# A change to a kernel

A Trainium2 kernel in raw Bass. Each change is traced through the code before it is run; then its result is given, and at the end why.

## The inputs

From the reference program:

~~~python
kernel_name = 'mk_cond_seq_d4_seqx_r4_55b397'
~~~

The reference program's inputs, by name, type and shape:

~~~text
x: float32 [2, 1024, 256]
cond_256: float32 [2, 64]
L0_cond_attn_gamma_w: float32 [256, 64]
L0_cond_attn_beta_w: float32 [256, 64]
L0_cond_W_q: float32 [256, 256]
L0_cond_W_k: float32 [256, 256]
L0_cond_W_v: float32 [256, 256]
L0_cond_W_o: float32 [256, 256]
L0_cond_attn_alpha_w: float32 [256, 64]
L0_cond_ffn_gamma_w: float32 [256, 64]
L0_cond_ffn_beta_w: float32 [256, 64]
L0_cond_gate_w: float32 [1024, 256]
L0_cond_hidden_w: float32 [1024, 256]
L0_cond_out_w: float32 [256, 1024]
L0_cond_out_b: float32 [256]
L0_cond_ffn_alpha_w: float32 [256, 64]
L1_cond_weight: float32 [256]
L1_cond_bias: float32 [256]
L1_cond_lin_w: float32 [256, 64]
L1_cond_lin_b: float32 [256]
L2_cond_norm_w: float32 [256, 64]
L2_cond_up_w: float32 [2048, 256]
L2_cond_down_w: float32 [256, 1024]
L3_cond_Wd: float32 [128, 256]
L3_cond_bd: float32 [128]
L3_cond_Wu: float32 [256, 128]
L3_cond_bu: float32 [256]
L3_cond_Wdd: float32 [32768, 64]
L3_cond_bdd: float32 [32768]
L3_cond_Wdu: float32 [32768, 64]
L3_cond_bdu: float32 [32768]
~~~

## The kernel

This version passes the check below. Parts that the changes do not touch are left out, as marked.

~~~python
from contextlib import ExitStack
import concourse.bass as bass
from concourse import mybir
F32 = mybir.dt.float32
F32R = mybir.dt.float32r
BF16 = mybir.dt.bfloat16
ALU = mybir.AluOpType
ACT = mybir.ActivationFunctionType
AX = mybir.AxisListType
B, S, D = 2, 1024, 256
T = B * S
P = 128
KD = D // P
CH = 512
NCH = T // CH
HEADS, HD = 16, 16
JH = 4
NQ = HEADS // JH
QUADS = B * NQ
NCOND = 64
HID = 1024
NJ = HID // P
BN = 128
KT = S // P
ROWS = 6 * HD
MROWS = ROWS + 3
SCALE = (HEADS / D) ** 0.5
STEPS = 2 * KT
MAXTILES = JH * KT * 2
RING = 3
UCOLS = (2 * KD * HID + NJ * D) // QUADS
HGROUPS = 16
GW = 4 * CH
MAGIC = 12582912.0
AG, AB, AA, FG, FB, FA, NRM, LIN = range(8)
V_OUTB, V_W, V_B, V_LINB, V_BU, V_BD = range(6)
Q_PARTS, K_PARTS = (0, 1, 2, 0, 1, 0), (0, 0, 0, 1, 1, 2)
def pieces(c, groups):
    return [[(kind, c) for kind in group.split()] for group in groups.split(",")]
def normalise(c):
    return pieces(c, "N1,N2,N3,W W1,W2,W3,S S1,S2,S3,S4")
def layer_norm(c):
    return pieces(c, "M2,M3,V V1,V2,V3,V4,R R1,R2,R3,R4")
def adapter(c):
    return pieces(c, "X1,X2,L L1 L2,Y Y1")
def gated_slots(c):
    slots = []
    for j in range(NJ + 2):
        slots.append([st for st, there in ((("G", c, j), j < NJ),
                                           (("H", c, j - 1), 1 <= j <= NJ),
                                           (("O", c, j - 2), j >= 2)) if there])
    slots[-1] += [("E", c), ("E1", c), ("M", c), ("M1", c)]
    return slots
def up_slots(c):
    slots = []
    tiles = CH // P
    for t in range(tiles + 2):
        slots.append(([("U", c, t, 0)] if t < tiles else [])
                     + ([("Z", c, t - 3)] if t >= 3 else [])
                     + ([("T", c, t - 2)] if t >= 2 else []))
        slots.append(([("U", c, t, 1), ("Q", c, t)] if t < tiles else [])
                     + ([("D", c, t - 2)] if t >= 2 else []))
    slots.append([("Z", c, tiles - 1)])
    return slots
def weave(slots, chain):
    out, n = [], 0
    for i, slot in enumerate(slots):
        out += slot
        while n < len(chain) * (i + 1) // len(slots):
            out += chain[n]
            n += 1
    return out
def schedule():
    tiles = CH // P
    out = sum(normalise(0), [])
    trail = []
    for c in range(NCH):
        slots = gated_slots(c)
        for i, step in enumerate(trail):
            slots[i] += step
        if c == 0:
            out += weave(slots, normalise(1))
            continue
        out += weave(slots, layer_norm(c - 1))
        up = up_slots(c - 1)
        trail = up[2 * tiles:]
        chain = adapter(c - 2) if c >= 2 else []
        chain += normalise(c + 1) if c + 1 < NCH else layer_norm(c)
        out += weave(up[:2 * tiles], chain)
    up = up_slots(NCH - 1)
    for i, step in enumerate(trail):
        up[i] += step
    out += weave(up[:len(trail)], [])
    out += weave(up[len(trail):], adapter(NCH - 2))
    return out + sum(adapter(NCH - 1), [])
def build(nc, x_in, cond_in, condw_in, vecs_in, w1_in, wo_in, ffn_in, up_in, down_in,
          hyp_in, wd_in, bdd_in, wu_in, bdu_in, ident_in, out):
    ctx = ExitStack()
    with ctx:
        origin = -(-nc.sbuf_base // 32) * 32
        cursor = [origin]
        def place(name, shape, dtype):
            size = 2 if dtype == BF16 else 4
            for n in shape[1:]:
                size *= n
            at = cursor[0]
            cursor[0] += -(-size // 32) * 32
            assert cursor[0] <= nc.sbuf_usable_end, (name, cursor[0])
            return nc.alloc_sbuf_tensor_at(name, list(shape), dtype, offset=at)
        def sem(name):
            return ctx.enter_context(nc.semaphore(name))
# ... lines 112 to 185 left out
        up_hi = place("up_hi", [P, KD, 2 * HID], F32R)
        up_lo = place("up_lo", [P, KD, 2 * HID], F32R)
        sq = place("sq", [P, KD, CH], F32)
        sqs = place("sqs", [P, CH], F32)
        std = place("std", [P, CH], F32)
        xn = place("xn", [P, KD, CH], F32)
        h2_hi = place("h2_hi", [P, KD, CH], F32R)
        h2_lo = place("h2_lo", [P, KD, CH], F32R)
        act_sb = place("act_sb", [P, 2, CH], F32)
        gf = place("gf", [P, 2, CH], F32)
        g_hi = place("g_hi", [P, 3, CH], F32R)
        g_lo = place("g_lo", [P, 3, CH], F32R)
        h3_hi = place("h3_hi", [P, KD, CH], F32R)
        h3_lo = place("h3_lo", [P, KD, CH], F32R)
        ht = place("ht", [P, 2, HID], F32)
        amax = place("amax", [P, 4, 4], F32)
        qb = place("qb", [P, 2, HID], BF16)
# ... lines 203 to 208 left out
        ps = ctx.enter_context(nc.psum_tensor("ps", [P, 8, CH], F32))
        d_qk = nc.dram_tensor("d_qk", (2, 3, QUADS, JH * HD, S), BF16).ap()
        d_o = nc.dram_tensor("d_o", (QUADS, JH * HD, S), F32).ap()
        d_l = nc.dram_tensor("d_l", (QUADS, JH * HD, S), F32).ap()
        d_hyp = nc.dram_tensor("d_hyp", (2 * B, HGROUPS * GW), F32).ap()
        def cs(c):
            return slice(c * CH, (c + 1) * CH)
        def three(pe, dst, pairs, start=True, stop=True):
            n = len(pairs)
            for i, (w_hi, w_lo, x_hi, x_lo) in enumerate(pairs):
                nc.tensor.matmul(dst, w_hi, x_hi, start=start and i == 0, stop=False)
                nc.tensor.matmul(dst, w_lo, x_hi, start=False, stop=False)
                last = nc.tensor.matmul(dst, w_hi, x_lo, start=False, stop=stop and i == n - 1)
            return last
# ... lines 223 to 238 left out
        with nc.Block() as block:
            @block.sync
            def _(sp):
# ... lines 242 to 259 left out
                for par in range(2):
                    sp.wait_ge(parts_stored[par], 16 * 4 * NCH // 2)
                sp.wait_ge(w1_loaded, 32)
                sp.wait_ge(ident_loaded, 16)
# ... lines 264 to 289 left out
                def square(c):
                    act.wait_ge(x_loaded[c], 16)
                    if c >= 2:
                        act.wait_ge(sqs1_done, c - 1)
                    nc.scalar.activation(sq1[:, c % 2], x_t[:, :, cs(c)],
                                         ACT.Square).then_inc(sq1_done, 1)
# ... lines 296 to 316 left out
                def mid(c, m):
                    act.wait_ge(rem_done, 4 * c + m + 1)
                    nc.scalar.copy(parts[:, c % 2, m, 1, :], rem[:, m, :]).then_inc(qk_mid, 1)
# ... lines 320 to 333 left out
            def _(dve):
                def sum_squares(c):
                    dve.wait_ge(sq1_done, c + 1)
                    if c >= 2:
                        dve.wait_ge(stat1_ready, c - 1)
                    nc.vector.tensor_tensor(sqs1[:, c % 2], sq1[:, c % 2, 0], sq1[:, c % 2, 1],
                                            ALU.add).then_inc(sqs1_done, 1)
# ... lines 341 to 346 left out
                for c in range(NCH):
                    b = c // 2
                    dve.wait_ge(std1_done, c + 1)
                    nc.vector.reciprocal(rstd1[:, c % 2], std1[:, c % 2]).then_inc(rstd1_done, 1)
                    dve.wait_ge(rstd1_done, c + 1)
                    if c >= 2:
# ... lines 353 to 366 left out
                def ternary():
                    dve.wait_ge(down_loaded, 16)
                    nc.vector.tensor_reduce(wmean[:, 0:1], down_raw[:].rearrange("p j d -> p (j d)"),
                                            axis=AX.X, op=ALU.add,
                                            apply_absolute_value=True).then_inc(wsum_done, 1)
                    dve.wait_ge(wsum_ready, 1)
                    nc.vector.tensor_scalar(wmean[:, 1:2], ps[:, 6, 0:1], 1.0 / HID, 1e-5,
# ... lines 374 to 479 left out
        CLOSE = STEPS - 4
        AHEAD = MAXTILES - CLOSE * 4
        GEN = (2, 9)
        ST_BANK, AV_BANK, HYP_BANK, MAX_BANK = 0, 4, 5, 6
        STACK_INC = 16 * 2 * len(Q_PARTS)
        def stack(buf, slot, rows, at, width):
            if isinstance(slot, int):
                return buf[0:rows, slot, at:at + width]
            flat = buf[0:rows].rearrange("p r c -> p (r c)")
            return flat[:, bass.ds(slot * (JH * S) + at, width)]
        with nc.Block() as block:
# ... lines 491 to 505 left out
                def load_neg(quad, slot):
                    for g in range(3):
                        flat = q_st[ROWS + g:ROWS + g + 1].rearrange("p r c -> p (r c)")
                        dst = (flat[:, slot * JH * S:(slot + 1) * JH * S] if isinstance(slot, int)
                               else flat[:, bass.ds(slot * (JH * S), JH * S)])
                        sp.dma_start(dst.rearrange("o (r q) -> o r q", q=P),
                                     max_parts[:, g, :]).then_inc(neg_loaded, 16)
                def load_group(group, gi):
                    src = (hyp_in[:, group * GW:(group + 1) * GW] if isinstance(group, int)
                           else hyp_in[:, bass.ds(group * GW, GW)])
                    sp.dma_start(hyp_w[:, gi], src).then_inc(hyp_loaded[gi], 16)
                def store_group(i, gi):
                    sp.wait_ge(hyp_out, 2 * i + gi + 2)
                    for j in range(4):
                        col = (2 * i + gi) * GW + j * CH
                        dst = (d_hyp[:, col:col + CH] if isinstance(i, int)
                               else d_hyp[:, bass.ds(col, CH)])
                        sp.dma_start(dst, hyp_sb[32 * j:32 * j + 2 * B, gi, :]).then_inc(
                            hyp_stored[gi], 16)
                def load_unit(i):
                    src = (ffn_in[:, i * UCOLS:(i + 1) * UCOLS] if isinstance(i, int)
                           else ffn_in[:, bass.ds(i * UCOLS, UCOLS)])
                    sp.dma_start(unit_raw[:], src).then_inc(unit_loaded, 16)
                def store_av(i, c):
                    sp.wait_ge(av_out, 2 * i + c + 2)
                    for j in range(JH):
                        for dram, row in ((d_o, 32 * j), (d_l, 32 * j + HD)):
                            if isinstance(i, int):
                                dst = dram[i, HD * j:HD * (j + 1), cs(c)]
                            else:
                                dst = dram[bass.ds(i, 1), HD * j:HD * (j + 1), cs(c)].rearrange(
                                    "i p t -> (i p) t")
                            sp.dma_start(dst, av_sb[row:row + HD, c, :]).then_inc(
                                av_stored[c], 16)
# ... lines 540 to 623 left out
                def exponentials(i, s):
                    g = i * STEPS + s
                    act.wait_ge(av_done, g + 1)
                    for pair in range(2):
                        act.wait_ge(st_ready, 2 * g + pair + 1)
                        nc.scalar.activation(probs[:, s % 2, 2 * pair:2 * pair + 2, :],
                                             ps[:, ST_BANK + 2 * pair:ST_BANK + 2 * pair + 2, :],
                                             ACT.Exp, scale=SCALE).then_inc(exp_done, 1)
                def sums_out(i, c):
                    act.wait_ge(av_done, i * STEPS + (KT * (c + 1) + 2))
                    act.wait_ge(av_stored[c], i * 128 + 16)
                    nc.scalar.copy(av_sb[:, c, :], ps[:, AV_BANK, :]).then_inc(av_out, 1)
                def generated_out(i, gi):
                    act.wait_ge(hyp_ready, 2 * i + gi + 1)
                    act.wait_ge(hyp_stored[gi], i * 64 + 16)
                    nc.scalar.copy(hyp_sb[:, gi, :], ps[:, HYP_BANK, :]).then_inc(hyp_out, 1)
                def quad_exps(i, last):
                    for s in range(STEPS):
                        if s + 1 < STEPS:
                            exponentials(i, s + 1)
                        elif not last:
                            exponentials(i + 1, 0)
                        if s % KT == KT - 1:
                            sums_out(i, s // KT)
                        if s - 2 in GEN:
                            generated_out(i, s // KT)
# ... lines 650 to 657 left out
            def _(dve):
                def maxima(quad, n0, n1):
                    for n in range(n0, n1):
                        dve.wait_ge(max_ready, quad * MAXTILES + n + 1)
                        nc.vector.reduce_max(tile_max[:, n:n + 1], ps[:, MAX_BANK + n % 2, :],
                                             AX.X).then_inc(max_done, 1)
# ... lines 664 to 713 left out
                for gen, _, _, hi, _ in jobs:
                    nc.vector.tensor_copy(hi, gen).then_inc(gen_step, 1)
                dve.wait_ge(gen_step, 12)
                for gen, _, _, hi, lo in jobs:
# ... lines 718 to 720 left out
            def _(pe):
                def max_tile(quad, slot, n):
                    j, qt_, half = n // (2 * KT), n // 2 % KT, n % 2
                    if not isinstance(quad, int) or quad * MAXTILES + n >= 2:
                        pe.wait_ge(max_done, quad * MAXTILES + (n - 1))
                    nc.tensor.matmul(ps[:, MAX_BANK + n % 2, :],
                                     stack(q_st, slot, ROWS, j * S + qt_ * P, P),
                                     stack(k_st, slot, ROWS, j * S + half * CH, CH),
                                     start=True, stop=True).then_inc(max_ready, 1)
                def transpose_maxima(quad):
                    pe.wait_ge(neg_ready, quad + 1)
                    if not isinstance(quad, int) or quad > 0:
                        pe.wait_ge(hyp_out, 2 * quad + 1)
                    nc.tensor.transpose(ps[:, HYP_BANK, 0:P], neg_max[:],
                                        ident32[:]).then_inc(neg_t_ready, 1)
                def scores(i, slot, s, pair):
                    c, kt = s // KT, s % KT
                    pe.wait_ge(exp_done, (i * STEPS + s) * 2 + (pair + 1))
                    for j in (2 * pair, 2 * pair + 1):
                        last = nc.tensor.matmul(
                            ps[:, ST_BANK + j, :],
                            stack(k_st, slot, MROWS, j * S + kt * P, P),
                            stack(q_st, slot, MROWS, j * S + c * CH, CH),
                            start=True, stop=True)
                    last.then_inc(st_ready, 1)
                def values(i, s, half):
                    c, kt = s // KT, s % KT
# ... lines 748 to 753 left out
                    if half == 0:
                        if s in (0, 2):
                            pe.wait_ge(v_staged, 2 * i + (1 if s == 0 else 2))
                        if kt == 0:
                            pe.wait_ge(av_out, 2 * i + (c + 1))
# ... lines 759 to 763 left out
                    if half == 1 or whole:
                        last.then_inc(av_done, 1)
                def generate(i, gi):
                    pe.wait_ge(hyp_loaded[gi], 16 * i + 16)
                    pe.wait_ge(hyp_out, 2 * i + (gi + 1))
                    if gi == 0:
                        pe.wait_ge(neg_split, 4 * i + 4)
                    for j in range(4):
                        last = nc.tensor.matmul(ps[32 * j:32 * j + 32, HYP_BANK, :], hyp_c[:],
                                                hyp_w[:, gi, j * CH:(j + 1) * CH],
                                                start=True, stop=True)
                    last.then_inc(hyp_ready, 1)
                def quad_products(i, tiles_of):
                    cur = i % RING
# ... lines 778 to 820 left out
        steps = schedule()
# ... lines 822 to 824 left out
        sq_done, sqs_done, stat_ready = sem("sq_done"), sem("sqs_done"), sem("stat_ready")
        std_done, rstd_done, scaled_done = sem("std_done"), sem("rstd_done"), sem("scaled_done")
        hf_done, n_hi_done, n_lo_done = sem("hf_done"), sem("n_hi_done"), sem("n_lo_done")
        g_ready, silu_done, gf_done = sem("g_ready"), sem("silu_done"), sem("gf_done")
# ... lines 829 to 831 left out
        u_ready, gelu_done, ht_done = sem("u_ready"), sem("gelu_done"), sem("ht_done")
# ... lines 833 to 839 left out
        up_loaded = [sem("up_loaded0"), sem("up_loaded1")]
        def nth(kinds):
            return {st: n for n, st in enumerate(s for s in steps if s[0] in kinds)}
        stat_n = nth(("S", "M", "V", "R"))
        root_n = nth(("S", "V", "R"))
        norm_n = nth(("S", "R"))
        pair_n = nth(("G", "U"))
        o4_n = nth(("N2", "X1"))
        def tile_no(c, t):
            return (CH // P) * c + t
        def pair_free(st):
            if st[0] == "G":
                return gf_done, NJ * st[1] + st[2] + 1
            return ht_done, 2 * tile_no(st[1], st[2]) + st[3] + 1
        pair_steps = list(pair_n)
        misc = []
        for st in steps:
            kind, c = st[0], st[1]
            tn = tile_no(c, st[2]) if kind in ("T", "D", "Z") else 0
# ... lines 859 to 868 left out
        misc_at = {(st, f): n for n, (st, f, _) in enumerate(misc)}
        def misc_bank(st, f=0):
            return 6 + misc_at[st, f] % 2
        def o4_read(n):
            kind, c = list(o4_n)[n]
            return (w_ready, 2 * c + 2) if kind == "N2" else (l1_ready, c + 1)
        def sq_read(n):
            st = list(root_n)[n]
            return (n_lo_done, 2 * norm_n[st] + 2) if st in norm_n else (sqs_done, stat_n[st] + 1)
        with nc.Block() as block:
            @block.sync
            def _(sp):
                def load_chunk(c):
                    if c:
                        sp.wait_ge(o4_lo_done, o4_n["N2", c - 1] + 1)
                    b, half = c // 2, c % 2
                    for k in range(KD):
                        for dst, dram in ((o_c, d_o), (l_c, d_l)):
                            rows = dram[b * NQ + 2 * k:b * NQ + 2 * k + 2, :, cs(half)]
                            sp.dma_start(dst[:, k, :], rows.rearrange("i r t -> (i r) t")).then_inc(
                                ol_loaded, 16)
# ... lines 890 to 908 left out
                for f in range(KD):
                    sp.wait_ge(out_stored[f], 16 * NCH)
            @block.gpsimd
            def _(pool):
                for u in range(8):
                    k, q = u // 4, u % 4
                    pool.wait_ge(up_loaded[u % 2], 16 * (u // 2 + 1))
                    nc.gpsimd.tensor_copy(up_hi[:, k, q * CH:(q + 1) * CH],
                                          up_raw[:, u % 2]).then_inc(up_hi_done, 1)
                    pool.wait_ge(up_hi_done, u + 1)
                    nc.gpsimd.tensor_tensor(up_lo[:, k, q * CH:(q + 1) * CH], up_raw[:, u % 2],
                                            up_hi[:, k, q * CH:(q + 1) * CH].bitcast(F32),
                                            ALU.subtract).then_inc(up_lo_done, 1)
            @block.scalar
            def _(act):
                def square(st_next):
                    n = root_n[st_next]
                    if n:
                        act.wait_ge(*sq_read(n - 1))
                    nc.scalar.activation(sq[:], x_t[:, :, cs(st_next[1])],
                                         ACT.Square).then_inc(sq_done, 1)
                def free_act_sb(st):
                    u = pair_n[st]
                    if u >= 2:
                        act.wait_ge(*pair_free(pair_steps[u - 2]))
                    return act_sb[:, u % 2], ps[:, 2 * (u % 2) + (st[0] == "U"), :]
                for st in steps:
# ... lines 936 to 950 left out
                    elif kind == "M2":
                        act.wait_ge(xc_done, c + 1)
                        square(("V", c))
                    elif kind == "V3":
                        act.wait_ge(x3_done, 2 * c + 2)
                        square(("R", c))
                    elif kind in ("S1", "V1", "R1"):
                        stat = (kind[0], c)
                        act.wait_ge(stat_ready, stat_n[stat] + 1)
                        if root_n[stat]:
                            act.wait_ge(scaled_done, root_n[stat])
                        e = 1 if kind == "V1" else 0
                        nc.scalar.activation(std[:], ps[:, misc_bank(stat), :], ACT.Sqrt,
                                             bias=eps[:, e:e + 1]).then_inc(std_done, 1)
                    elif kind in ("S3", "R3"):
                        act.wait_ge(scaled_done, root_n[kind[0], c] + 1)
                        if c:
                            act.wait_ge(*((g_ready, NJ * c) if kind == "S3" else
                                          (u_ready, 2 * tile_no(c, 0))))
                        for k in range(KD):
                            if kind == "S3":
                                nc.scalar.activation(
                                    h2_hi[:, k], xn[:, k], ACT.Identity,
                                    bias=cv[:, FB, k, b:b + 1],
                                    scale=cv[:, FG, k, b:b + 1]).then_inc(n_hi_done, 1)
                            else:
                                nc.scalar.activation(
                                    h3_hi[:, k], xn[:, k], ACT.Identity,
                                    scale=norm_s[:, k, b:b + 1]).then_inc(n_hi_done, 1)
                    elif kind == "G":
                        n = NJ * c + st[2]
                        dst, src = free_act_sb(st)
                        act.wait_ge(g_ready, n + 1)
                        nc.scalar.activation(dst, src, ACT.Silu).then_inc(silu_done, 1)
                    elif kind == "H":
# ... lines 986 to 990 left out
                    elif kind == "E":
                        act.wait_ge(out_ready, NJ * c + NJ)
                        if c:
                            act.wait_ge(x2_done, 2 * c)
# ... lines 995 to 1000 left out
                    elif kind == "U":
                        n = 2 * tile_no(c, st[2]) + st[3]
                        dst, src = free_act_sb(st)
                        act.wait_ge(u_ready, n + 1)
                        nc.scalar.activation(dst, src, ACT.Gelu).then_inc(gelu_done, 1)
                    elif kind == "T":
# ... lines 1007 to 1027 left out
            def _(dve):
                def sum_squares(st_next):
                    dve.wait_ge(sq_done, root_n[st_next] + 1)
                    dve.wait_ge(stat_ready, stat_n[st_next]) if stat_n[st_next] else None
                    nc.vector.tensor_tensor(sqs[:], sq[:, 0], sq[:, 1],
                                            ALU.add).then_inc(sqs_done, 1)
                def scaled(stat, dst):
                    n = root_n[stat]
                    dve.wait_ge(std_done, n + 1)
                    nc.vector.reciprocal(std[:], std[:]).then_inc(rstd_done, 1)
                    dve.wait_ge(rstd_done, n + 1)
                    nc.vector.tensor_tensor(dst, x_t[:, :, cs(stat[1])],
                                            std[:].unsqueeze(1).broadcast_to([P, KD, CH]),
                                            ALU.mult).then_inc(scaled_done, 1)
                    dve.wait_ge(scaled_done, n + 1)
                for st in steps:
# ... lines 1044 to 1046 left out
                    if kind == "N1":
                        dve.wait_ge(ol_loaded, 64 * c + 64)
                        nc.vector.reciprocal(l_c[:], l_c[:]).then_inc(linv_done, 1)
                        dve.wait_ge(linv_done, c + 1)
                        nc.vector.tensor_tensor(o_c[:], o_c[:], l_c[:],
                                                ALU.mult).then_inc(onorm_done, 1)
                    elif kind == "N3":
                        dve.wait_ge(onorm_done, c + 1)
                        dve.wait_ge(o4_hi_done, o4_n["N2", c] + 1)
                        nc.vector.tensor_tensor(o4_lo[:], o_c[:], o4_hi[:].bitcast(F32),
                                                ALU.subtract).then_inc(o4_lo_done, 1)
                    elif kind == "X2":
                        dve.wait_ge(o4_hi_done, o4_n["X1", c] + 1)
                        nc.vector.tensor_tensor(o4_lo[:], xc, o4_hi[:].bitcast(F32),
                                                ALU.subtract).then_inc(o4_lo_done, 1)
# ... lines 1062 to 1068 left out
                        sum_squares(("S", c))
                    elif kind == "M3":
                        sum_squares(("V", c))
                    elif kind == "V4":
                        sum_squares(("R", c))
                    elif kind == "M1":
                        dve.wait_ge(stat_ready, stat_n["M", c] + 1)
                        nc.vector.tensor_tensor(
                            xc, xc,
                            ps[:, misc_bank(("M", c)), :].unsqueeze(1).broadcast_to([P, KD, CH]),
                            ALU.subtract).then_inc(xc_done, 1)
                    elif kind == "V2":
                        scaled(("V", c), xc)
                        for k in range(KD):
                            nc.vector.tensor_scalar(xc[:, k], xc[:, k], ln_scale[:, k:k + 1],
                                                    ln_bias[:, k, b:b + 1], ALU.mult,
                                                    ALU.add).then_inc(x3_done, 1)
                    elif kind in ("S2", "R2"):
                        n = norm_n[kind[0], c]
                        if n:
                            dve.wait_ge(n_hi_done, 2 * n)
                        scaled((kind[0], c), xn[:])
                        for k in range(KD):
                            if kind == "S2":
                                nc.vector.tensor_scalar(sq[:, k], xn[:, k],
                                                        cv[:, FG, k, b:b + 1],
                                                        cv[:, FB, k, b:b + 1], ALU.mult,
                                                        ALU.add).then_inc(hf_done, 1)
                            else:
                                nc.vector.tensor_scalar(sq[:, k], xn[:, k],
                                                        norm_s[:, k, b:b + 1], None,
                                                        ALU.mult).then_inc(hf_done, 1)
                    elif kind in ("S4", "R4"):
                        n = norm_n[kind[0], c]
                        hi, lo = (h2_hi, h2_lo) if kind == "S4" else (h3_hi, h3_lo)
                        for k in range(KD):
                            dve.wait_ge(hf_done, 2 * n + k + 1)
                            dve.wait_ge(n_hi_done, 2 * n + k + 1)
                            nc.vector.tensor_tensor(lo[:, k], sq[:, k], hi[:, k].bitcast(F32),
                                                    ALU.subtract).then_inc(n_lo_done, 1)
                    elif kind == "G":
                        n = NJ * c + st[2]
# ... lines 1111 to 1123 left out
                    elif kind == "E1":
                        for f in range(KD):
                            dve.wait_ge(y_out, 2 * c + f + 1)
                            nc.vector.tensor_tensor(xc[:, f], xc[:, f], y_sb[:, f],
                                                    ALU.add).then_inc(x2_done, 1)
                        dve.wait_ge(x2_done, 2 * c + 2)
                        dve.wait_ge(stat_ready, stat_n["M", c])
                        nc.vector.tensor_tensor(sqs[:], xc[:, 0], xc[:, 1],
                                                ALU.add).then_inc(sqs_done, 1)
                    elif kind == "U":
# ... lines 1134 to 1139 left out
                    elif kind == "Q":
# ... lines 1141 to 1146 left out
                        nc.vector.tensor_reduce(a[:, 0:1], h, axis=AX.X, op=ALU.max,
                                                apply_absolute_value=True).then_inc(q_step, 1)
                        dve.wait_ge(q_step, 7 * n + 1)
                        nc.vector.tensor_scalar(a[:, 1:2], a[:, 0:1], 1e-5, None,
                                                ALU.max).then_inc(q_step, 1)
                        dve.wait_ge(q_step, 7 * n + 2)
                        nc.vector.reciprocal(a[:, 2:3], a[:, 1:2]).then_inc(q_step, 1)
                        nc.vector.tensor_scalar(a[:, 3:4], a[:, 1:2], wmean[:, 1:2], 1.0 / 127.0,
                                                ALU.mult, ALU.mult).then_inc(q_step, 1)
# ... lines 1156 to 1179 left out
                        nc.vector.tensor_scalar(dnf[:], ps[:, misc_bank(("L", c)), :],
                                                vecs[:, V_BD, 0:1], 0.0, ALU.add,
                                                ALU.max).then_inc(dnf_done, 1)
# ... lines 1183 to 1194 left out
            def _(pe):
                def take_misc(st, f=0):
                    n = misc_at[st, f]
                    if n >= 2:
                        pe.wait_ge(*misc[n - 2][2])
                    return ps[:, misc_bank(st, f), :]
                def take_pair(st):
                    u = pair_n[st]
                    if u >= 2:
                        pe.wait_ge(*pair_free(pair_steps[u - 2]))
                    return ps[:, 2 * (u % 2), :], ps[:, 2 * (u % 2) + 1, :]
                for st in steps:
                    kind, c = st[0], st[1]
                    b = c // 2
                    if kind == "W":
                        pe.wait_ge(o4_hi_done, o4_n["N2", c] + 1)
                        pe.wait_ge(o4_lo_done, o4_n["N2", c] + 1)
                        for f in range(KD):
                            fs = slice(f * P, (f + 1) * P)
# ... lines 1214 to 1216 left out
                    elif kind in ("S", "M", "V", "R"):
                        dst = take_misc(st)
                        pe.wait_ge(sqs_done, stat_n[st] + 1)
                        nc.tensor.matmul(dst, mean_w[:], sqs[:], start=True,
                                         stop=True).then_inc(stat_ready, 1)
                    elif kind == "G":
                        j = st[2]
                        banks = take_pair(st)
                        if j == 0:
                            pe.wait_ge(n_hi_done, 2 * norm_n["S", c] + 2)
                            pe.wait_ge(n_lo_done, 2 * norm_n["S", c] + 2)
                        for which in range(2):
                            pairs = []
                            for k in range(KD):
                                at = k * 2 * HID + which * HID + j * P
                                pairs.append((ffn_hi[:, at:at + P], ffn_lo[:, at:at + P],
                                              h2_hi[:, k], h2_lo[:, k]))
                            last = three(pe, banks[which], pairs)
                        last.then_inc(g_ready, 1)
                    elif kind == "O":
                        j = st[2]
# ... lines 1238 to 1242 left out
                        for f in range(KD):
                            at = KD * 2 * HID + j * D + f * P
                            last = three(pe, ps[:, 4 + f, :], [
                                (ffn_hi[:, at:at + P], ffn_lo[:, at:at + P], g_hi[:, n % 3],
                                 g_lo[:, n % 3])], start=j == 0, stop=j == NJ - 1)
                        last.then_inc(out_ready, 1)
                    elif kind == "U":
                        t, jj = st[2], st[3]
                        if (t, jj) == (0, 0):
                            pe.wait_ge(n_hi_done, 2 * norm_n["R", c] + 2)
                            pe.wait_ge(n_lo_done, 2 * norm_n["R", c] + 2)
                            if c == 0:
                                pe.wait_ge(up_lo_done, 8)
                        banks = take_pair(st)
                        ts = slice(t * P, (t + 1) * P)
                        for which in range(2):
                            us = slice(which * HID + jj * CH, which * HID + (jj + 1) * CH)
                            last = three(pe, banks[which], [
                                (h3_hi[:, k, ts], h3_lo[:, k, ts], up_hi[:, k, us],
                                 up_lo[:, k, us]) for k in range(KD)])
                        last.then_inc(u_ready, 1)
                    elif kind == "T":
                        n = tile_no(c, st[2])
                        dst = take_misc(st).bitcast(BF16)
                        pe.wait_ge(qb_done, n + 1)
                        for j in range(NJ):
                            last = nc.tensor.transpose(dst[:, j * P:(j + 1) * P],
                                                       qb[:, n % 2, j * P:(j + 1) * P], ident16[:])
                        last.then_inc(t_ready, 1)
                    elif kind == "D":
                        n = tile_no(c, st[2])
                        dst = take_misc(st)
                        pe.wait_ge(qt_done, n + 1)
                        for j in range(NJ):
                            last = nc.tensor.matmul(dst[:, 0:D], qt[:, j], tern[:, j],
                                                    start=j == 0, stop=j == NJ - 1)
                        last.then_inc(d_ready, 1)
                    elif kind == "Z":
                        n = tile_no(c, st[2])
                        dst = take_misc(st)
                        pe.wait_ge(y_done, n + 1)
                        for k in range(KD):
                            last = nc.tensor.transpose(dst[:, k * P:(k + 1) * P],
                                                       ytok[:, n % 2, k * P:(k + 1) * P],
                                                       ident32[:])
                        last.then_inc(z_ready, 1)
                    elif kind == "L":
                        dst = take_misc(st)
                        pe.wait_ge(o4_hi_done, o4_n["X1", c] + 1)
                        pe.wait_ge(o4_lo_done, o4_n["X1", c] + 1)
                        three(pe, dst, [(wd_hi[:, b, k], wd_lo[:, b, k], o4_hi[:, k], o4_lo[:, k])
                                        for k in range(KD)]).then_inc(l1_ready, 1)
# ... lines 1295 to 1308 left out
    def halves(a):
        return np.ascontiguousarray(a.reshape(KD, P, -1).transpose(1, 0, 2))
    def quads(w):
        return w.reshape(NQ, JH, HD, D).transpose(0, 2, 1, 3).reshape(D, D)
# ... lines 1313 to 1317 left out
    tiles = L0_cond_out_w.T.reshape(NJ, P, D).transpose(1, 0, 2).reshape(P, NJ * D)
# ... lines 1319 to 1339 left out
def kernel(**inputs):
# ... lines 1341 to 1345 left out
    for name, a in laid_out(**{k: np.asarray(v) for k, v in inputs.items()}).items():
        a = np.ascontiguousarray(a)
        arrays[f"in_{name}"] = a
        args.append(nc.dram_tensor(f"in_{name}", a.shape, mybir.dt.from_np(a.dtype),
                                   kind="ExternalInput").ap())
    y = nc.dram_tensor("out_y", (D, T), F32, kind="ExternalOutput").ap()
# ... lines 1352 to 1355 left out
~~~

## The check

Each version is built for the chip and then run in the instruction-level simulator with its race detector on. The run must end, and the outputs must be finite and agree with the reference within bounds. A version can fail by a data race, a semaphore race, a deadlock, NaN or inf, wrong values, a read of memory that it has not written, or a refusal by the build. The simulator fills memory that was never written with NaN and refuses most reads of bytes that still belong to an earlier tile.

## Change 1, to the kernel above

~~~diff
--- before.py
+++ after.py
@@ -35,64 +35,46 @@
 AG, AB, AA, FG, FB, FA, NRM, LIN = range(8)
 V_OUTB, V_W, V_B, V_LINB, V_BU, V_BD = range(6)
 Q_PARTS, K_PARTS = (0, 1, 2, 0, 1, 0), (0, 0, 0, 1, 1, 2)
-def pieces(c, groups):
-    return [[(kind, c) for kind in group.split()] for group in groups.split(",")]
-def normalise(c):
-    return pieces(c, "N1,N2,N3,W W1,W2,W3,S S1,S2,S3,S4")
-def layer_norm(c):
-    return pieces(c, "M2,M3,V V1,V2,V3,V4,R R1,R2,R3,R4")
-def adapter(c):
-    return pieces(c, "X1,X2,L L1 L2,Y Y1")
-def gated_slots(c):
-    slots = []
-    for j in range(NJ + 2):
-        slots.append([st for st, there in ((("G", c, j), j < NJ),
-                                           (("H", c, j - 1), 1 <= j <= NJ),
-                                           (("O", c, j - 2), j >= 2)) if there])
-    slots[-1] += [("E", c), ("E1", c), ("M", c), ("M1", c)]
-    return slots
-def up_slots(c):
-    slots = []
-    tiles = CH // P
-    for t in range(tiles + 2):
-        slots.append(([("U", c, t, 0)] if t < tiles else [])
-                     + ([("Z", c, t - 3)] if t >= 3 else [])
-                     + ([("T", c, t - 2)] if t >= 2 else []))
-        slots.append(([("U", c, t, 1), ("Q", c, t)] if t < tiles else [])
-                     + ([("D", c, t - 2)] if t >= 2 else []))
-    slots.append([("Z", c, tiles - 1)])
-    return slots
-def weave(slots, chain):
-    out, n = [], 0
-    for i, slot in enumerate(slots):
-        out += slot
-        while n < len(chain) * (i + 1) // len(slots):
-            out += chain[n]
-            n += 1
-    return out
+NORM = ("N1", "N2", "N3", "W W1", "W2", "W3", "S S1", "S2", "S3", "S4", "S5")
+NORM_AT = (0, 0, 1, 2, 2, 3, 4, 4, 5, 5, 6)
+LAYER = ("E2", "M M1", "M2", "M3", "V V1", "V2", "V3", "V4", "V5", "R R1", "R2", "R3", "R4", "R5")
+LAYER_AT = (-1, 0, 0, 0, 1, 2, 2, 3, 3, 4, 4, 5, 5, 6)
+ADAPTER = ("X1", "X2", "L L1 L2", "Y Y1")
+ADAPTER_AT = (1, 1, 2, 3)
+ORDER = (("G", 0), ("G", 1), ("G", 2), ("U", 0), ("G", 3), ("U", 1), ("U", 2), ("U", 3))
 def schedule():
     tiles = CH // P
-    out = sum(normalise(0), [])
-    trail = []
+    first = {part: NJ * n for n, part in enumerate(ORDER)}
+    slots = [(kind, c, *((j,) if kind == "G" else (j // 2, j % 2)))
+             for kind, c in ORDER for j in range(NJ)]
+    behind = [[] for _ in range(len(slots) + NJ)]
+    def chain(c, begin, kinds, places):
+        for group, at in zip(kinds, places):
+            behind[min(begin + at, len(behind) - 1)] += [(kind, c) for kind in group.split()]
     for c in range(NCH):
-        slots = gated_slots(c)
-        for i, step in enumerate(trail):
-            slots[i] += step
-        if c == 0:
-            out += weave(slots, normalise(1))
-            continue
-        out += weave(slots, layer_norm(c - 1))
-        up = up_slots(c - 1)
-        trail = up[2 * tiles:]
-        chain = adapter(c - 2) if c >= 2 else []
-        chain += normalise(c + 1) if c + 1 < NCH else layer_norm(c)
-        out += weave(up[:2 * tiles], chain)
-    up = up_slots(NCH - 1)
-    for i, step in enumerate(trail):
-        up[i] += step
-    out += weave(up[:len(trail)], [])
-    out += weave(up[len(trail):], adapter(NCH - 2))
-    return out + sum(adapter(NCH - 1), [])
+        for t in range(tiles):
+            s = first["U", c] + 2 * t + 1
+            behind[s].append(("Q", c, t))
+            for kind, lag in (("T", 3), ("D", 4), ("Z", 5)):
+                behind[s + lag].append((kind, c, t))
+    for c in range(NCH):
+        for j in range(NJ):
+            s = first["G", c] + j
+            behind[s + 1].append(("H", c, j))
+            behind[s + 2].append(("O", c, j))
+        behind[s + 2] += [("E", c), ("E1", c)]
+    for c in range(1, NCH):
+        chain(c, first["G", c] - NJ, NORM, NORM_AT)
+    for c in range(NCH):
+        chain(c, first["U", c] - NJ, LAYER, LAYER_AT)
+    for c in range(NCH):
+        chain(c, first["U", c] + 2 * tiles + 4, ADAPTER, ADAPTER_AT)
+    out = [(kind, 0) for kind in " ".join(NORM).split()]
+    for n, steps in enumerate(behind):
+        if n < len(slots):
+            out.append(slots[n])
+        out += steps
+    return out
 def build(nc, x_in, cond_in, condw_in, vecs_in, w1_in, wo_in, ffn_in, up_in, down_in,
           hyp_in, wd_in, bdd_in, wu_in, bdu_in, ident_in, out):
     ctx = ExitStack()
@@ -189,14 +171,12 @@
         sqs = place("sqs", [P, CH], F32)
         std = place("std", [P, CH], F32)
         xn = place("xn", [P, KD, CH], F32)
-        h2_hi = place("h2_hi", [P, KD, CH], F32R)
-        h2_lo = place("h2_lo", [P, KD, CH], F32R)
+        n_hi = place("n_hi", [P, 2, KD, CH], F32R)
+        n_lo = place("n_lo", [P, 2, KD, CH], F32R)
         act_sb = place("act_sb", [P, 2, CH], F32)
         gf = place("gf", [P, 2, CH], F32)
         g_hi = place("g_hi", [P, 3, CH], F32R)
         g_lo = place("g_lo", [P, 3, CH], F32R)
-        h3_hi = place("h3_hi", [P, KD, CH], F32R)
-        h3_lo = place("h3_lo", [P, KD, CH], F32R)
         ht = place("ht", [P, 2, HID], F32)
         amax = place("amax", [P, 4, 4], F32)
         qb = place("qb", [P, 2, HID], BF16)
@@ -869,6 +849,9 @@
         misc_at = {(st, f): n for n, (st, f, _) in enumerate(misc)}
         def misc_bank(st, f=0):
             return 6 + misc_at[st, f] % 2
+        def norm_read(n):
+            kind, c = list(norm_n)[n]
+            return (g_ready, NJ * (c + 1)) if kind == "S" else (u_ready, 2 * tile_no(c + 1, 0))
         def o4_read(n):
             kind, c = list(o4_n)[n]
             return (w_ready, 2 * c + 2) if kind == "N2" else (l1_ready, c + 1)
@@ -951,7 +934,7 @@
                     elif kind == "M2":
                         act.wait_ge(xc_done, c + 1)
                         square(("V", c))
-                    elif kind == "V3":
+                    elif kind == "V4":
                         act.wait_ge(x3_done, 2 * c + 2)
                         square(("R", c))
                     elif kind in ("S1", "V1", "R1"):
@@ -962,20 +945,20 @@
                         e = 1 if kind == "V1" else 0
                         nc.scalar.activation(std[:], ps[:, misc_bank(stat), :], ACT.Sqrt,
                                              bias=eps[:, e:e + 1]).then_inc(std_done, 1)
-                    elif kind in ("S3", "R3"):
+                    elif kind in ("S4", "R4"):
                         act.wait_ge(scaled_done, root_n[kind[0], c] + 1)
-                        if c:
-                            act.wait_ge(*((g_ready, NJ * c) if kind == "S3" else
-                                          (u_ready, 2 * tile_no(c, 0))))
+                        n = norm_n[kind[0], c]
+                        if n >= 2:
+                            act.wait_ge(*norm_read(n - 2))
                         for k in range(KD):
-                            if kind == "S3":
+                            if kind == "S4":
                                 nc.scalar.activation(
-                                    h2_hi[:, k], xn[:, k], ACT.Identity,
+                                    n_hi[:, n % 2, k], xn[:, k], ACT.Identity,
                                     bias=cv[:, FB, k, b:b + 1],
                                     scale=cv[:, FG, k, b:b + 1]).then_inc(n_hi_done, 1)
                             else:
                                 nc.scalar.activation(
-                                    h3_hi[:, k], xn[:, k], ACT.Identity,
+                                    n_hi[:, n % 2, k], xn[:, k], ACT.Identity,
                                     scale=norm_s[:, k, b:b + 1]).then_inc(n_hi_done, 1)
                     elif kind == "G":
                         n = NJ * c + st[2]
@@ -1033,8 +1016,6 @@
                                             ALU.add).then_inc(sqs_done, 1)
                 def scaled(stat, dst):
                     n = root_n[stat]
-                    dve.wait_ge(std_done, n + 1)
-                    nc.vector.reciprocal(std[:], std[:]).then_inc(rstd_done, 1)
                     dve.wait_ge(rstd_done, n + 1)
                     nc.vector.tensor_tensor(dst, x_t[:, :, cs(stat[1])],
                                             std[:].unsqueeze(1).broadcast_to([P, KD, CH]),
@@ -1069,27 +1050,30 @@
                         sum_squares(("S", c))
                     elif kind == "M3":
                         sum_squares(("V", c))
-                    elif kind == "V4":
+                    elif kind == "V5":
                         sum_squares(("R", c))
+                    elif kind in ("S2", "V2", "R2"):
+                        dve.wait_ge(std_done, root_n[kind[0], c] + 1)
+                        nc.vector.reciprocal(std[:], std[:]).then_inc(rstd_done, 1)
                     elif kind == "M1":
                         dve.wait_ge(stat_ready, stat_n["M", c] + 1)
                         nc.vector.tensor_tensor(
                             xc, xc,
                             ps[:, misc_bank(("M", c)), :].unsqueeze(1).broadcast_to([P, KD, CH]),
                             ALU.subtract).then_inc(xc_done, 1)
-                    elif kind == "V2":
+                    elif kind == "V3":
                         scaled(("V", c), xc)
                         for k in range(KD):
                             nc.vector.tensor_scalar(xc[:, k], xc[:, k], ln_scale[:, k:k + 1],
                                                     ln_bias[:, k, b:b + 1], ALU.mult,
                                                     ALU.add).then_inc(x3_done, 1)
-                    elif kind in ("S2", "R2"):
+                    elif kind in ("S3", "R3"):
                         n = norm_n[kind[0], c]
                         if n:
                             dve.wait_ge(n_hi_done, 2 * n)
                         scaled((kind[0], c), xn[:])
                         for k in range(KD):
-                            if kind == "S2":
+                            if kind == "S3":
                                 nc.vector.tensor_scalar(sq[:, k], xn[:, k],
                                                         cv[:, FG, k, b:b + 1],
                                                         cv[:, FB, k, b:b + 1], ALU.mult,
@@ -1098,13 +1082,13 @@
                                 nc.vector.tensor_scalar(sq[:, k], xn[:, k],
                                                         norm_s[:, k, b:b + 1], None,
                                                         ALU.mult).then_inc(hf_done, 1)
-                    elif kind in ("S4", "R4"):
+                    elif kind in ("S5", "R5"):
                         n = norm_n[kind[0], c]
-                        hi, lo = (h2_hi, h2_lo) if kind == "S4" else (h3_hi, h3_lo)
                         for k in range(KD):
                             dve.wait_ge(hf_done, 2 * n + k + 1)
                             dve.wait_ge(n_hi_done, 2 * n + k + 1)
-                            nc.vector.tensor_tensor(lo[:, k], sq[:, k], hi[:, k].bitcast(F32),
+                            nc.vector.tensor_tensor(n_lo[:, n % 2, k], sq[:, k],
+                                                    n_hi[:, n % 2, k].bitcast(F32),
                                                     ALU.subtract).then_inc(n_lo_done, 1)
                     elif kind == "G":
                         n = NJ * c + st[2]
@@ -1126,8 +1110,10 @@
                             dve.wait_ge(y_out, 2 * c + f + 1)
                             nc.vector.tensor_tensor(xc[:, f], xc[:, f], y_sb[:, f],
                                                     ALU.add).then_inc(x2_done, 1)
+                    elif kind == "E2":
                         dve.wait_ge(x2_done, 2 * c + 2)
-                        dve.wait_ge(stat_ready, stat_n["M", c])
+                        if stat_n["M", c]:
+                            dve.wait_ge(stat_ready, stat_n["M", c])
                         nc.vector.tensor_tensor(sqs[:], xc[:, 0], xc[:, 1],
                                                 ALU.add).then_inc(sqs_done, 1)
                     elif kind == "U":
@@ -1225,12 +1211,13 @@
                         if j == 0:
                             pe.wait_ge(n_hi_done, 2 * norm_n["S", c] + 2)
                             pe.wait_ge(n_lo_done, 2 * norm_n["S", c] + 2)
+                        n = norm_n["S", c] % 2
                         for which in range(2):
                             pairs = []
                             for k in range(KD):
                                 at = k * 2 * HID + which * HID + j * P
                                 pairs.append((ffn_hi[:, at:at + P], ffn_lo[:, at:at + P],
-                                              h2_hi[:, k], h2_lo[:, k]))
+                                              n_hi[:, n, k], n_lo[:, n, k]))
                             last = three(pe, banks[which], pairs)
                         last.then_inc(g_ready, 1)
                     elif kind == "O":
@@ -1255,10 +1242,11 @@
                                 pe.wait_ge(up_lo_done, 8)
                         banks = take_pair(st)
                         ts = slice(t * P, (t + 1) * P)
+                        n = norm_n["R", c] % 2
                         for which in range(2):
                             us = slice(which * HID + jj * CH, which * HID + (jj + 1) * CH)
                             last = three(pe, banks[which], [
-                                (h3_hi[:, k, ts], h3_lo[:, k, ts], up_hi[:, k, us],
+                                (n_hi[:, n, k, ts], n_lo[:, n, k, ts], up_hi[:, k, us],
                                  up_lo[:, k, us]) for k in range(KD)])
                         last.then_inc(u_ready, 1)
                     elif kind == "T":
~~~

### Trace

1. The diff, in order.
- Schedule: `NORM`, `LAYER`, `ADAPTER`, `ORDER` and `behind` replace `weave`. S, V and R chains gain a fifth link, and `E2` is split from `E1`.
- Storage: `h2_*` and `h3_*` become `n_hi`, `n_lo` with two slots.
- `norm_read(n)` is new and waits on `g_ready` or `u_ready`.
- ACT: the square for R moves to `V4`. The hi writes move to `S4`/`R4`, into slot `n % 2`.
- DVE: the reciprocal moves into `S2/V2/R2`. Scaling moves to `S3/V3/R3`, the lo part to `S5/R5`, R's sum of squares to `V5`, and the `sqs` sum to `E2`.
- PE: G and U read `n_hi`/`n_lo` at `norm_n[...] % 2`.

2. Schedule positions. NJ=8, tiles=4. `first`: G0 0, G1 8, G2 16, U0 24, G3 32, U1 40, U2 48, U3 56. There are 64 slots and `behind` has 72 entries. The furthest per-tile entry is Z(3,3) at 63+5=68. Adapter 3 starts at 68 and lands at 69, 69, 70, 71. All are in range. `zip` could drop a group silently: NORM has 11 groups against 11 places, LAYER 14 against 14, ADAPTER 4 against 4. Nothing is dropped.

3. Do two chains that share `sq`, `sqs`, `std` and `xn` interleave? NORM 1 occupies 0-6, NORM 2 8-14, LAYER 0 15-22, NORM 3 24-30, LAYER 1 31-38, LAYER 2 39-46, LAYER 3 47-54. They are disjoint. Root order is S0 S1 S2 V0 R0 S3 V1 R1 V2 R2 V3 R3, the same for every engine that walks `steps`.

4. Data order across kinds. E/E1 sit at 9, 17, 25, 41; E2 at 15, 31, 39, 47, each after its own E1. Z(c,3) is at U+12 and X1 at U+13: for c=0, 36 then 37. H follows G by one slot and O by two. E(0) is in `behind[9]` and O(1,0) in `behind[10]`, so banks 4 and 5 are evacuated in list order before the next group. T, D and Z lag Q by 3, 4 and 5. The old up_slots gave Q at 2t+1, T at 2t+4, D at 2t+5 and Z at 2t+6, the same lags.

5. Slots of `n_hi`. `norm_n`: S0 0, S1 1, S2 2, R0 3, S3 4, R1 5, R2 6, R3 7. The slots are 0,1,0,1,0,1,0,1. Does every overwrite wait for the last reader two norms back?
- n=2 (at 13) waits `g_ready` 8, the last G0 (slot 7).
- n=3 (at 21) waits `g_ready` 16, the last G1 (slot 15).
- n=4 (at 29) waits `g_ready` 24, the last G2 (slot 23).
- n=5 (at 37) waits `u_ready` 2*tile_no(1,0)=8, the last U0 (slot 31).
- n=6 (at 45) waits `g_ready` 32, the last G3 (slot 39).
- n=7 (at 53) waits `u_ready` 16, the last U1 (slot 47).
Each count is exact, and each increment hangs on the last matmul of the step. The Trainium skill's TensorE page says matmuls complete in program order, so that increment covers the earlier ones. No wait points forward.

6. `n_lo` has no direct wait on its readers. DVE waits `dve.wait_ge(n_hi_done, 2 * n + k + 1)`, and ACT raised that after `act.wait_ge(*norm_read(n - 2))`. The order carries through.

7. Reads on PE. G at j=0 waits `n_hi_done` and `n_lo_done` at 2*norm_n+2. U0 waits 8 (n=3), produced by 22 for slot 24. U2 waits 14, produced by 46 for slot 48. U3 waits 16, produced by 54 for slot 56. G1 waits 4, produced by 6; G3 waits 10, produced by 30. The slot index on the reading side uses the same `norm_n`, so writer and reader agree. On first use both slots are written before being read.

8. The split reciprocal. `S2/V2/R2` waits `std_done` root_n+1, then inverts `std` in place. Does `scaled` keep the same-engine wait? Yes: `dve.wait_ge(rstd_done, n + 1)`. The skill's VectorE page warns that DRAIN does not protect such a read. ACT cannot overwrite `std` in between, because the next Sqrt waits `scaled_done` root_n, which counts every earlier scaling.

9. `sq` and `xn`. S3 waits `n_hi_done` 2n before writing `xn`, covering ACT's reads for the previous norm. DVE's reads of `xn` come after the `scaled_done` wait. Writing hf into `sq` follows the sum of squares through `sqs_done`, PE, Sqrt and `std_done`. Square V0 waits `sq_read` of S2, `n_lo_done` 6, from S5 at 14. Square S3 waits `n_lo_done` 8, from R5 at 22. Square R waits `sqs_done` of V. All are earlier.

10. `V3` writes `xc`, and its scaled data is guarded by the wait at the end of `scaled`. ACT's `V4` waits `x3_done` 2c+2, then DVE `V5` waits `sq_done`, then PE R waits `sqs_done`. The list order is V3, V4, V5, R: no cycle.

11. `E2`. For c=0 `stat_n["M",0]` is 3 (S0, S1, S2 before it), so it waits `stat_ready` 3 before writing `sqs`. For c=1 it is 7. `x2_done` 2c+2 protects the reads of `xc`. For c=1 the semaphore may already stand at 6, since E1(2) was at 25; DVE is the only incrementer, so the lower wait stays valid. PE M follows one slot later.

12. Pair banks 0-3 now pass between G2, U0, G3 and U1 without a gap. `take_pair` waits `pair_free(pair_steps[u - 2])`, rebuilt from `steps`. For U(0,0,0), u=24, this is G(2,6): `gf_done` 23. For G(3,0), u=32, it is U(0,3,0): `ht_done` 7. `act_sb` uses the same function. The tile number runs on from U1 to U2, where U2's tile 8 takes the place a next tile had inside a chunk.

13. Misc banks 6/7 follow `misc`, rebuilt from the new list. Printed readers such as Sqrt and M1 come immediately after their producer group. The full list of readers is partly left out.

14. `o4` order is now N2 0-3, X1 4-7. `load_chunk(c)` waits `o4_n["N2", c-1]+1`, that is c, as chunks proceed. X1(0) follows N2(3), whose release is `w_ready` 8. NORM 3 now precedes adapter 0, which it formerly followed; the SP lines that order loads against output stores are left out, so no fault is claimed.

15. Space: `n_hi` takes 2*2*512*4 = 8192 B, equal to the two old hi tiles, and `n_lo` likewise. ACT and DVE operands stay in SBUF, and F32R slices keep shape [P, CH] or [P, 128]. No stale `h2`, `h3` or old step name remains in the printed code.

16. Forecast: no fault is met. The riskiest access is the overwrite of `n_hi[:, n % 2]` across kinds S and R, closed by `act.wait_ge(*norm_read(n - 2))` with counts 8, 16, 24, 8, 32, 16. The remaining risk sits in left-out lines that might assume the old order.

Verdict before the run: it passes the check (chance of passing: 87 in 100).

### Result

The version passed the check.

## Why change 1 passed

A near version deadlocked:

~~~text
DeadlockException: Deadlock detected!
simulate(): machine quiescent with 33 timeline(s) still parked — deadlock:
  core 0 I-4205: parked on SemWait { wait: SyncWait { sync_type: semaphore, id: 172, ant_name: Some("o4_lo_done"), wait_mode: sem_ge_imm, wait_value: Some(3), wait_reg: None }, receive_overhead_ns: 0 }
  core 0 I-4332: parked on SemWait { wait: SyncWait { sync_type: semaphore, id: 192, ant_name: Some("xc_done"), wait_mode: sem_ge_imm, wait_value: Some(1), wait_reg: None }, receive_overhead_ns: 4 }
[cut]
~~~

From that version to this one (the hunks that bear on the fault; 13 others are left out):

~~~diff
--- before.py
+++ after.py
@@ -36,28 +36,20 @@
 V_OUTB, V_W, V_B, V_LINB, V_BU, V_BD = range(6)
 Q_PARTS, K_PARTS = (0, 1, 2, 0, 1, 0), (0, 0, 0, 1, 1, 2)
-def NORM_PLACES(early):
-    kinds = ("N1", "N2", "N3", "W W1", "W2", "W3", "S S1", "S2", "S3", "S4")
-    at = (0, 0, 1, 2, 2, 3, 4, 4, 5, 6) if early else (-7, -6, -5, -3, 1, 2, 3, 4, 5, 6)
-    return lambda g: ([g + a for a in at], kinds)
-NORM_PLACES = [NORM_PLACES(False), NORM_PLACES(True)]
-def LN_PLACES(u, last):
-    kinds = ("M2", "M3", "V V1", "V2", "V3", "V4", "R R1", "R2", "R3", "R4")
-    at = (0, 0, 1, 2, 3, 3, 4, 5, 6, 7)
-    return [u + a for a in at], kinds
-def ADAPTER_PLACES(z, last):
-    kinds = ("X1", "X2", "L L1 L2", "Y Y1")
-    at = (1, 1, 2, 3) if not last else (0, 0, 0, 0)
-    return [z + a for a in at], kinds
+NORM = ("N1", "N2", "N3", "W W1", "W2", "W3", "S S1", "S2", "S3", "S4", "S5")
+NORM_AT = (0, 0, 1, 2, 2, 3, 4, 4, 5, 5, 6)
+LAYER = ("E2", "M M1", "M2", "M3", "V V1", "V2", "V3", "V4", "V5", "R R1", "R2", "R3", "R4", "R5")
+LAYER_AT = (-1, 0, 0, 0, 1, 2, 2, 3, 3, 4, 4, 5, 5, 6)
+ADAPTER = ("X1", "X2", "L L1 L2", "Y Y1")
+ADAPTER_AT = (1, 1, 2, 3)
+ORDER = (("G", 0), ("G", 1), ("G", 2), ("U", 0), ("G", 3), ("U", 1), ("U", 2), ("U", 3))
 def schedule():
     tiles = CH // P
-    order = [("G", 0)]
-    for c in range(1, NCH):
-        order += [("G", c), ("U", c - 1)]
-    order.append(("U", NCH - 1))
-    first = {part: NJ * n for n, part in enumerate(order)}
-    behind = [[] for _ in range(NJ * len(order) + 24)]
-    def chain(c, placed):
-        for slot, group in placed:
-            behind[slot] += [(kind, c) for kind in group.split()]
+    first = {part: NJ * n for n, part in enumerate(ORDER)}
+    slots = [(kind, c, *((j,) if kind == "G" else (j // 2, j % 2)))
+             for kind, c in ORDER for j in range(NJ)]
+    behind = [[] for _ in range(len(slots) + NJ)]
+    def chain(c, begin, kinds, places):
+        for group, at in zip(kinds, places):
+            behind[min(begin + at, len(behind) - 1)] += [(kind, c) for kind in group.split()]
     for c in range(NCH):
         for t in range(tiles):
@@ -72,17 +64,11 @@
             behind[s + 2].append(("O", c, j))
         behind[s + 2] += [("E", c), ("E1", c)]
-        behind[s + 4] += [("M", c), ("M1", c)]
+    for c in range(1, NCH):
+        chain(c, first["G", c] - NJ, NORM, NORM_AT)
     for c in range(NCH):
-        if c:
-            g = first["G", c] - NJ
-            chain(c, zip(*NORM_PLACES[c == 1](g)))
-        u = first["U", c] - NJ
-        chain(c, zip(*LN_PLACES(u, c == NCH - 1)))
+        chain(c, first["U", c] - NJ, LAYER, LAYER_AT)
     for c in range(NCH):
-        z = first["U", c] + 2 * tiles - 1 + 5
-        chain(c, zip(*ADAPTER_PLACES(z, c == NCH - 1)))
-    out = [(kind, 0) for kind in "N1 N2 N3 W W1 W2 W3 S S1 S2 S3 S4".split()]
-    slots = [(part[0], part[1], *((j,) if part[0] == "G" else (j // 2, j % 2)))
-             for part in order for j in range(NJ)]
+        chain(c, first["U", c] + 2 * tiles + 4, ADAPTER, ADAPTER_AT)
+    out = [(kind, 0) for kind in " ".join(NORM).split()]
     for n, steps in enumerate(behind):
         if n < len(slots):
@@ -1123,6 +1111,8 @@
                             nc.vector.tensor_tensor(xc[:, f], xc[:, f], y_sb[:, f],
                                                     ALU.add).then_inc(x2_done, 1)
+                    elif kind == "E2":
                         dve.wait_ge(x2_done, 2 * c + 2)
-                        dve.wait_ge(stat_ready, stat_n["M", c])
+                        if stat_n["M", c]:
+                            dve.wait_ge(stat_ready, stat_n["M", c])
                         nc.vector.tensor_tensor(sqs[:], xc[:, 0], xc[:, 1],
                                                 ALU.add).then_inc(sqs_done, 1)
~~~

The order that breaks most easily is the mean subtraction against its readers. ACT's `M2` does `act.wait_ge(xc_done, c + 1)`, and only DVE's `M1` raises `xc_done`. `M1` needs E, E1, the `sqs` sum and PE's M first. Engines walk `steps` in order, so M2 must stand in the list behind E and behind every other ACT step that DVE and PE need to reach `M1` (rule from the code).

In the near version `order` puts U0 at 16, so u=8. M2 and M3 of chunk 0 land in `behind[8]`, E and E1 in `behind[9]`, M and M1 in `behind[8 + 3]` = 11 (`s + 4`, s=7). ACT stops at M2 before it issues E(0), whose output E1 needs. The message agrees: `xc_done`, value 1. The parked `o4_lo_done` value 3 is likely downstream: N3(2), in slot 11, sits behind DVE's M3, which waits for M2's square.

Here `ORDER` puts U0 at 24, so E/E1 sit at 9, E2 at 15 and M, M1, M2 at 16 in that order, because `LAYER` lists "M M1" before "M2". The other chunks have E1 at 17, 25, 41 and E2 at 31, 39, 47. The two-slot `n_hi` stays safe through `act.wait_ge(*norm_read(n - 2))`.

On a chip. No chip run of this version is shown, and a pass in the simulator leaves that open.

The trace in hindsight. The forecast was right. Step 4 decided it, placing E/E1 at 9, 17, 25, 41 and E2 at 15, 31, 39, 47; step 11 put M behind E2. The order M1 before M2, on which the near version deadlocked, follows from those positions and `LAYER` but was never stated; step 16 ranked the slot reuse of `n_hi` above it. The recounted slots, norm indices and semaphore values agree with the code. Step 13 leaned on left-out readers of `misc`, and step 14 on left-out SP lines. The pass settles both for the simulator.

To carry over. When a static step list is reordered for several in-order engines, place every waiting step after the whole chain that raises its semaphore, across engines, including chains placed by a separate offset such as E, M and M1 against M2.
